# Moving the low halves of the expert weights from the vector engine to GpSimd in the attention pipeline

A Trainium2 kernel in raw Bass, reviewed for correctness before it was run.

## The reference

~~~python
import numpy as np
import jax
import jax.numpy as jnp
def _softmax(x, axis=-1):
    return jax.nn.softmax(x, axis=axis)
def _gelu(x):
    return jax.nn.gelu(x, approximate=True)
def _silu(x):
    return jax.nn.silu(x)
def _sigmoid(x):
    return jax.nn.sigmoid(x)
def _layernorm(x, axis=-1, eps=1e-05):
    m = jnp.mean(x, axis=axis, keepdims=True)
    v = jnp.var(x, axis=axis, keepdims=True)
    return (x - m) / jnp.sqrt(v + eps)
def _scatter_add(tgt, idx, src, axis=0):
    return tgt.at[idx].add(src)
def _segment_sum(src, seg, n):
    return jax.ops.segment_sum(src, seg, n)
kernel_name = 'mk_adaln_d1_jaxref_r8_807a4a'
def setup_inputs(seed: int=0):
    np.random.seed(seed)
    _w = jnp.asarray
    def _L0_attn_setup():
        import jax, jax.numpy as jnp
        import numpy as np
        NUM_HEADS = 16
        D_MODEL = 128
        D_K = D_MODEL // NUM_HEADS
        MAX_SEQ_LEN = 512
        ROPE_BASE = 10000.0
        BATCH = 2
        SEQ_LEN = 256
        def _rope_tables(seq_len, d_k, base=ROPE_BASE):
            theta = 1.0 / base ** (jnp.arange(0, d_k, 2, dtype=jnp.float32) / d_k)
            m = jnp.arange(seq_len, dtype=jnp.float32)
            m_theta = jnp.outer(m, theta)
            ang = jnp.concatenate([m_theta, m_theta], axis=-1)
            return (jnp.cos(ang), jnp.sin(ang))
        def _apply_rope(x, cos, sin):
            d2 = x.shape[-1] // 2
            x1, x2 = (x[..., :d2], x[..., d2:])
            x_flip = jnp.concatenate([-x2, x1], axis=-1)
            return x * cos + x_flip * sin
        key = jax.random.key(seed)
        kx, kq, kk, kv, ko = jax.random.split(key, 5)
        s = 1.0 / np.sqrt(D_MODEL)
        x = jax.random.normal(kx, (BATCH, SEQ_LEN, D_MODEL), dtype=jnp.float32)
        W_Q = jax.random.uniform(kq, (D_MODEL, D_MODEL), jnp.float32, -s, s)
        W_K = jax.random.uniform(kk, (D_MODEL, D_MODEL), jnp.float32, -s, s)
        W_V = jax.random.uniform(kv, (D_MODEL, D_MODEL), jnp.float32, -s, s)
        W_O = jax.random.uniform(ko, (D_MODEL, D_MODEL), jnp.float32, -s, s)
        return {'x': x, 'W_Q': W_Q, 'W_K': W_K, 'W_V': W_V, 'W_O': W_O}
    _L0_attn_in = _L0_attn_setup()
    def _L0_ffn_setup():
        import jax, jax.numpy as jnp
        import numpy as np
        E = 8
        K = 2
        key = jax.random.key(seed)
        ks = jax.random.split(key, 6)
        B, S, D, F = (4, 256, 128, 512)
        s_d = 1.0 / np.sqrt(D).astype(np.float32)
        s_f = 1.0 / np.sqrt(F).astype(np.float32)
        return {'x': jax.random.normal(ks[0], (B, S, D), jnp.float32), 'ln_w': jnp.ones((D,), jnp.float32), 'Wg': jax.random.normal(ks[1], (D, E), jnp.float32) * s_d, 'bg': jnp.zeros((E,), jnp.float32), 'W1a': jax.random.normal(ks[2], (E, D, F), jnp.float32) * s_d, 'b1a': jnp.zeros((E, F), jnp.float32), 'W1b': jax.random.normal(ks[3], (E, D, F), jnp.float32) * s_d, 'b1b': jnp.zeros((E, F), jnp.float32), 'W2': jax.random.normal(ks[4], (E, F, D), jnp.float32) * s_f, 'b2': jnp.zeros((E, D), jnp.float32)}
    _L0_ffn_in = _L0_ffn_setup()
    _L0_c = _w((lambda *s: np.random.randn(*s).astype(np.float32) * 0.05)(16, 128))
    _L0_wmod = _w((lambda *s: np.random.randn(*s).astype(np.float32) * 0.05)(128, 6 * 128) * 128 ** (-0.5))
    _d = {'L0_attn_x': _L0_attn_in['x'], 'L0_attn_W_Q': _L0_attn_in['W_Q'], 'L0_attn_W_K': _L0_attn_in['W_K'], 'L0_attn_W_V': _L0_attn_in['W_V'], 'L0_attn_W_O': _L0_attn_in['W_O'], 'L0_ffn_ln_w': _L0_ffn_in['ln_w'], 'L0_ffn_Wg': _L0_ffn_in['Wg'], 'L0_ffn_bg': _L0_ffn_in['bg'], 'L0_ffn_W1a': _L0_ffn_in['W1a'], 'L0_ffn_b1a': _L0_ffn_in['b1a'], 'L0_ffn_W1b': _L0_ffn_in['W1b'], 'L0_ffn_b1b': _L0_ffn_in['b1b'], 'L0_ffn_W2': _L0_ffn_in['W2'], 'L0_ffn_b2': _L0_ffn_in['b2'], 'L0_c': _L0_c, 'L0_wmod': _L0_wmod}
    _x0 = _d['L0_attn_x']
    _d['L0_attn_x'] = jax.random.normal(jax.random.fold_in(jax.random.key(seed), 1), (16, 256, 128), dtype=_x0.dtype)
    del _x0
    return _d
def reference(L0_attn_x, L0_attn_W_Q, L0_attn_W_K, L0_attn_W_V, L0_attn_W_O, L0_ffn_ln_w, L0_ffn_Wg, L0_ffn_bg, L0_ffn_W1a, L0_ffn_b1a, L0_ffn_W1b, L0_ffn_b1b, L0_ffn_W2, L0_ffn_b2, L0_c, L0_wmod):
    def _L0_attn_ref(x, W_Q, W_K, W_V, W_O):
        import jax, jax.numpy as jnp
        import numpy as np
        NUM_HEADS = 16
        D_MODEL = 128
        D_K = D_MODEL // NUM_HEADS
        MAX_SEQ_LEN = 512
        ROPE_BASE = 10000.0
        BATCH = 2
        SEQ_LEN = 256
        def _rope_tables(seq_len, d_k, base=ROPE_BASE):
            theta = 1.0 / base ** (jnp.arange(0, d_k, 2, dtype=jnp.float32) / d_k)
            m = jnp.arange(seq_len, dtype=jnp.float32)
            m_theta = jnp.outer(m, theta)
            ang = jnp.concatenate([m_theta, m_theta], axis=-1)
            return (jnp.cos(ang), jnp.sin(ang))
        def _apply_rope(x, cos, sin):
            d2 = x.shape[-1] // 2
            x1, x2 = (x[..., :d2], x[..., d2:])
            x_flip = jnp.concatenate([-x2, x1], axis=-1)
            return x * cos + x_flip * sin
        B, S, _ = x.shape
        def proj(W):
            y = jnp.einsum('bsd,ed->bse', x, W)
            return y.reshape(B, S, NUM_HEADS, D_K).transpose(0, 2, 1, 3)
        Q, K, V = (proj(W_Q), proj(W_K), proj(W_V))
        cos, sin = _rope_tables(S, D_K)
        Q = _apply_rope(Q, cos, sin)
        K = _apply_rope(K, cos, sin)
        scores = jnp.einsum('bhsd,bhtd->bhst', Q, K) / jnp.sqrt(jnp.float32(D_K))
        causal = jnp.tril(jnp.ones((S, S), dtype=bool))
        scores = jnp.where(causal[None, None], scores, -jnp.inf)
        attn = jax.nn.softmax(scores, axis=-1)
        out = jnp.einsum('bhst,bhtd->bhsd', attn, V)
        out = out.transpose(0, 2, 1, 3).reshape(B, S, D_MODEL)
        return jnp.einsum('bsd,ed->bse', out, W_O)
    def _L0_ffn_ref(x, ln_w, Wg, bg, W1a, b1a, W1b, b1b, W2, b2):
        import jax, jax.numpy as jnp
        import numpy as np
        E = 8
        K = 2
        B, S, D = x.shape
        eps = jnp.finfo(x.dtype).eps
        xn = x * jax.lax.rsqrt(jnp.mean(x * x, axis=-1, keepdims=True) + eps) * ln_w
        logits = xn @ Wg + bg
        vals, idx = jax.lax.top_k(logits, K)
        topk_w = jax.nn.softmax(vals, axis=-1)
        we = jnp.sum(jax.nn.one_hot(idx, E, dtype=x.dtype) * topk_w[..., None], axis=-2)
        T = B * S
        xf = xn.reshape(T, D)
        wef = we.reshape(T, E).T
        def step(acc, params):
            W1a_e, b1a_e, W1b_e, b1b_e, W2_e, b2_e, w_e = params
            a = xf @ W1a_e + b1a_e
            b = xf @ W1b_e + b1b_e
            y = jax.nn.silu(a) * b @ W2_e + b2_e
            return (acc + w_e[:, None] * y, None)
        out0 = jnp.zeros_like(xf)
        out, _ = jax.lax.scan(step, out0, (W1a, b1a, W1b, b1b, W2, b2, wef))
        return out.reshape(B, S, D)
    x = L0_attn_x
    mod = (_silu(L0_c) @ L0_wmod).reshape(L0_c.shape[0], 6, 1, -1)
    sa, ca, ga, sb, cb, gb = (mod[:, 0], mod[:, 1], mod[:, 2], mod[:, 3], mod[:, 4], mod[:, 5])
    ga = (2 * (ga >= 0) - 1) * jnp.maximum(jnp.abs(ga), 0.25)
    gb = (2 * (gb >= 0) - 1) * jnp.maximum(jnp.abs(gb), 0.25)
    h = _layernorm(x, axis=-1) * (1 + ca) + sa
    x = x + ga * _L0_attn_ref(h, L0_attn_W_Q, L0_attn_W_K, L0_attn_W_V, L0_attn_W_O)
    h = _layernorm(x, axis=-1) * (1 + cb) + sb
    x = x + gb * _L0_ffn_ref(h, L0_ffn_ln_w, L0_ffn_Wg, L0_ffn_bg, L0_ffn_W1a, L0_ffn_b1a, L0_ffn_W1b, L0_ffn_b1b, L0_ffn_W2, L0_ffn_b2)
    return x
_drawn_inputs = setup_inputs
def setup_inputs(seed=0):
    import zlib
    import numpy as np
    out = dict(_drawn_inputs(seed))
    spreads = {'L0_ffn_ln_w': (1.0, 0.2),
     'L0_ffn_bg': (0.0, 0.318),
     'L0_ffn_b1a': (0.0, 0.663),
     'L0_ffn_b1b': (0.0, 0.689),
     'L0_ffn_b2': (0.0, 0.438)}
    factors = {'L0_attn_W_Q': 8.0, 'L0_attn_W_K': 8.0, 'L0_attn_W_V': 3.501, 'L0_attn_W_O': 3.563}
    for name, (base, spread) in spreads.items():
        noise = np.random.default_rng([zlib.crc32(name.encode()), seed]).standard_normal(out[name].shape)
        drawn = base * np.exp(spread * noise) if base else spread * noise
        out[name] = jnp.asarray(drawn.astype(out[name].dtype))
    for name, factor in factors.items():
        out[name] = (out[name] * factor).astype(out[name].dtype)
    return out
~~~

## The kernel before

This version passed the check below.

Parts that the change does not touch are left out, as marked.

~~~python
from contextlib import ExitStack
import numpy as np
import concourse.bass as bass
from concourse import mybir
F32 = mybir.dt.float32
F16 = mybir.dt.float16
BF16 = mybir.dt.bfloat16
I32 = mybir.dt.int32
U32 = mybir.dt.uint32
ALU = mybir.AluOpType
ACT = mybir.ActivationFunctionType
AX = mybir.AxisListType
P = 128
B, S, D = 16, 256, 128
H, DK = 16, 8
E, K, F = 8, 2, 512
NS = S // P
HG = 4
SLOT = P // HG
FB = F // P
TS = 256
NT = (B * S * K + E * (TS - 1)) // TS
REGION = B * S + TS
ROWS = E * REGION + TS
ROWW = D + 4
W_IDX, W_WGT = D, D + 1
NOUT = B * S * K
CHUNK = F // NS
SM_SCALE = float(1.0 / np.sqrt(np.float32(DK)))
EPS_LN = 1e-5
EPS_RMS = float(np.finfo(np.float32).eps)
MASKED = -1e30
C_COS, C_SIN, C_E, C_BASE, C_TOK, C_POW, C_J = 0, 8, 16, 24, 32, 36, 40
# ... lines 34 to 47 left out
def build(nc, x_in, wq, wk, wv, wo, ln_w, wg, bg, w1a, b1a, w1b, b1b, w2, b2, c_in, wmod, const32,
          const16, constb, dummy_in, out):
    ctx = ExitStack()
    with ctx:
        def sb(name, shape, dt=F32):
            return ctx.enter_context(nc.sbuf_tensor(name, shape, dt))
        def sem(name):
            return ctx.enter_context(nc.semaphore(name))
        def steps(name, names):
            return Steps(sem(name), names)
        mod_rows = nc.dram_tensor("mod_rows", [B, 4 * D], F32).ap()
        rows = nc.dram_tensor("expert_rows", [ROWS, ROWW], F32).ap()
        outs = nc.dram_tensor("expert_outs", [NOUT, D], F32).ap()
# ... lines 61 to 164 left out
        banks = [ctx.enter_context(nc.psum_tensor(f"bank{i}", [P, 512], F32)) for i in range(8)]
        row_bank, col_bank = banks[0:2], banks[2:4]
        o_bank, chain_a, chain_b, tail_bank = banks[4:8]
        chain_a16, chain_b16 = chain_a[:].bitcast(F16), chain_b[:].bitcast(F16)
        consts_in = sem("consts_in")
        x_in0, x_in1 = sem("x_in0"), sem("x_in1")
        moe_consts_in = sem("moe_consts_in")
        dummies_out = sem("dummies_out")
        mod_out, gb_in = sem("mod_out"), sem("gb_in")
        init_vec, init_pool = sem("init_vec"), sem("init_pool")
        setup_pe = steps("setup_pe", "c_t w_t mod_t")
        setup_act = steps("setup_act", "silu b1 w_hi")
        setup_vec = steps("setup_vec", "w_lo scale shift copied abs_a abs_b sign_a sign_b sgn_a sgn_b gate_a gate_b plus1")
        wstage_in = [sem("wstage_in0"), sem("wstage_in1")]
        mod_in = [sem("mod_in0"), sem("mod_in1")]
        pad_in = [[[sem(f"pad_in{h}{p}{g}") for g in range(HG)] for p in range(2)] for h in range(2)]
        pe0 = steps("pe0", "x_t proj0 proj1 t0 t1")
        vecn = steps("vecn", "stats0 stats1 aggr0 aggr1 var xhat0 xhat1")
        pooln = steps("pooln", "rstd")
        vec0 = steps("vec0", "cos0 sin0a sin0b cos1 sin1a sin1b hi0 hi1 w_lo")
        act0 = steps("act0", "h32 h_hi v0 v1 khi0 khi1 w_hi ev0 ev1")
        pool0 = steps("pool0", "h_lo zero_m turn0 turn1 qlo0 klo0 qlo1 klo1")
        rows_ready, max_ready = sem("rows_ready"), sem("max_ready")
        vec1 = steps("vec1", "m0a m1a m0b m1b")
        pe1 = steps("pe1", "ta tb")
        act1 = steps("act1", "v_aug eva evb")
        cols_ready, probs_ready, probs_used, group_saved = sem("cols_ready"), sem("probs_ready"), sem("probs_used"), sem("group_saved")
        pe3a = steps("pe3a", "o0 o1 on_t wo")
        vec3a = steps("vec3a", "rs0 on0 rs1 on1 on_lo gated")
        act3a = steps("act3a", "on_hi")
        pool3a = steps("pool3a", "resid")
        pe3b = steps("pe3b", "xn_t logits")
        vec3b = steps("vec3b", "stats0 stats1 aggr0 aggr1 var xhat0 xhat1 ms xn0 xn1 logits max0 max1 idx0 idx1 idxf chosen member gap")
        act3b = steps("act3b", "sq0 sq1 xn_t xn_hi egap")
        pool3b = steps("pool3b", "rstd scaled shifted rms xn_lo")
        pe_rank = steps("pe_rank", "ranks")
        vec_place = steps("vec_place", "rank filled den w1 at w2 pos_f pos_i copy tok tok_on")
        sent = [sem("sent0"), sem("sent1")]
        table = sem("table")
        padded = sem("padded")
# ... lines 205 to 213 left out
        TABLE_STEPS = 18
        N_CONST = 14
        N_MOE_CONST = 3
        def number(n):
            return n // 2, n % 2, 2
        def pipeline(eng, iteration):
# ... lines 220 to 242 left out
        @block.sync
        def _(sp):
            sp.dma_start(c_sb[:], c_in).then_inc(consts_in, 16)
            sp.dma_start(ident32[:], const32[:, NC32:NC32 + P]).then_inc(consts_in, 16)
            sp.dma_start(wmod_sb[:], wmod).then_inc(consts_in, 16)
            sp.dma_start(c32[:], const32[:, 0:NC32]).then_inc(consts_in, 16)
            sp.dma_start(x_sb[:, 0:4, :], x_view[:, 0:4, :]).then_inc(x_in0, 16)
            for n, w in enumerate((wq, wk, wv, wo)):
                sp.dma_start(wraw[:, n, :], w).then_inc(consts_in, 16)
            sp.dma_start(c16[:], const16).then_inc(consts_in, 16)
            sp.dma_start(cb[:], constb).then_inc(consts_in, 16)
            sp.dma_start(wg_sb[:], wg).then_inc(consts_in, 16)
            sp.dma_start(x_sb[:, 4:, :], x_view[:, 4:, :]).then_inc(x_in1, 16)
            sp.wait_ge(mod_out, 16)
            def iteration(i, placing, routing, closing, s2, s1, s0, norm):
                if s0:
                    b = plus(i, 2)
                    m, par, _ = b
                    if due(vec0.after(plus(b, -2), "w_lo")):
                        sp.wait_ge(vec0.sem, vec0.after(plus(b, -2), "w_lo"))
                    sp.dma_start(wstage[:, par, 0, :], w1a_v[m, par]).then_inc(wstage_in[par], 16)
                    sp.dma_start(wstage[:, par, 1, :], w1b_v[m, par]).then_inc(wstage_in[par], 16)
                    sp.dma_start(wstage[:, par, 2, :].rearrange("p (c d) -> p c d", d=D), w2_v[m, par]).then_inc(wstage_in[par], 16)
                if s2:
                    m, par, _ = i
                    if due(pool3b.after(plus(i, -2), "shifted")):
                        sp.wait_ge(pool3b.sem, pool3b.after(plus(i, -2), "shifted"))
                    sp.dma_start(mod_b[:, par, :], mod_rows[bass.ds(times(i, 1), 1), :].broadcast_to([P, 4 * D])).then_inc(mod_in[par], 16)
                if s0:
                    b = plus(i, 2)
                    par = b[1]
                    sp.wait_ge(act0.sem, act0.after(b, "ev1"))
                    for half in range(2):
                        if due(times(plus(b, -2), H, 8 * (half + 1))):
                            sp.wait_ge(cols_ready, times(plus(b, -2), H, 8 * (half + 1)))
                        for g in range(HG):
                            at = slice(SLOT * g, SLOT * g + SLOT)
                            heads = k_pad[at, par, :, :].rearrange("p (j g) t -> p j g t", g=HG)[:, 2 * half:2 * half + 2, g, :]
                            sp.dma_start(heads, qk_t[at, par, HG + 2 * half:HG + 2 * half + 2, :]).then_inc(pad_in[half][par][g], 16)
            pipeline(sp, iteration)
            sp.wait_ge(cols_ready, B * H)
            sp.dma_start(gb_sb, mod_rows[:, 3 * D:].unsqueeze(0).broadcast_to([P, B, D])).then_inc(gb_in, 16)
            sp.wait_ge(table, TABLE_STEPS)
            for e in range(E):
                v = sp.value_load(tab_i[0:1, 0, e:e + 1], min_val=0, max_val=ROWS - TS)
                sp.dma_start(rows[bass.ds(v, TS), :].rearrange("(s p) w -> p s w", p=P), dummy_sb[:]).then_inc(padded, 16)
            sp.wait_ge(padded, 16 * E)
            sp.wait_ge(sent[0], 64 * B // 2)
            sp.wait_ge(sent[1], 64 * B // 2)
            sp.wait_ge(dummies_out, 16)
            def load(j):
# ... lines 294 to 296 left out
                v = sp.value_load(tile_row[0:1, bass.ds(times(j, 1), 1)], min_val=0, max_val=ROWS - TS)
                sp.dma_start(g_in[:, r, :, :], rows[bass.ds(v, TS), :].rearrange("(s p) w -> p s w", p=P)).then_inc(g_arrived[r], 16)
            in_fours(sp, 0, NT, load)
            for r in range(4):
# ... lines 301 to 311 left out
        def _(pool):
            nc.gpsimd.memset(k_pad[:, 0], 0.0).then_inc(init_pool, 1)
            nc.gpsimd.memset(k_pad[:, 1], 0.0).then_inc(init_pool, 1)
            nc.gpsimd.memset(v_aug[:], 0.0).then_inc(init_pool, 1)
            pool.wait_ge(init_pool, 3)
            nc.gpsimd.memset(v_aug[:, :, :, :, DK:DK + 1], 1.0).then_inc(init_pool, 1)
            nc.gpsimd.memset(send[:], 0.0).then_inc(init_pool, 1)
            pool.wait_ge(consts_in, 16 * N_CONST)
            pool.wait_ge(init_vec, 2)
            power = c32[:, C_POW:C_POW + NS]
            def send_rows(b, n):
                s, k = n // K, n % K
                pool.wait_ge(vec_place.sem, vec_place.after(b, "tok"))
                pool.nop(nofuse=True)
                pool.indirect_dma_start(out=rows, out_offset=bass.IndirectOffsetOnAxis(ap=pos_i[:, b[1], s, k:k + 1], axis=0),
                                        in_=send[:, b[1], k, s, :], in_offset=None).then_inc(sent[b[1]], 16)
            def iteration(i, placing, routing, closing, s2, s1, s0, norm):
                bn, b0, ba, bb, bs = plus(i, 3), plus(i, 2), plus(i, -1), plus(i, -2), plus(i, -3)
                if s0:
                    pool.wait_ge(act0.sem, act0.after(b0, "h_hi"))
                    nc.gpsimd.tensor_tensor(ht_lo[:], ht32[:], ht_hi[:], ALU.subtract).then_inc(pool0.sem, 1)
                    if due(pe1.after(plus(b0, -2), "tb")):
                        pool.wait_ge(pe1.sem, pe1.after(plus(b0, -2), "tb"))
                    pool.nop(nofuse=True)
                    nc.gpsimd.memset(qk_tok[:, b0[1], :, 0:H, 3 * DK:3 * DK + 1], 0.0).then_inc(pool0.sem, 1)
                if routing:
                    par = bb[1]
                    pool.wait_ge(vec3b.sem, vec3b.after(bb, "var"))
                    nc.gpsimd.tensor_tensor(rstd3[:], ve3[:], power, ALU.pow).then_inc(pool3b.sem, 1)
                    pool.wait_ge(vec3b.sem, vec3b.after(bb, "xhat1"))
                    nc.gpsimd.tensor_tensor(h_s[:], xhat3[:], mod_b[:, par, 2 * D:3 * D].unsqueeze(1).broadcast_to([P, NS, D]), ALU.mult).then_inc(pool3b.sem, 1)
                    pool.wait_ge(pool3b.sem, pool3b.after(bb, "scaled"))
                    nc.gpsimd.tensor_tensor(h_m[:], h_s[:], mod_b[:, par, D:2 * D].unsqueeze(1).broadcast_to([P, NS, D]), ALU.add).then_inc(pool3b.sem, 1)
                if s0:
                    add_turned(b0, 0)
                    add_turned(b0, 1)
                if routing:
                    pool.wait_ge(vec3b.sem, vec3b.after(bb, "ms"))
                    nc.gpsimd.tensor_tensor(rms[:], ms[:], power, ALU.pow).then_inc(pool3b.sem, 1)
                if s0:
                    low_parts(b0, 0)
                    low_parts(b0, 1)
                if placing:
                    send_rows(bs, 0)
                if closing:
                    pool.wait_ge(vec3a.sem, vec3a.after(ba, "gated"))
                    xs = x_sb[:, bass.ds(times(ba, NS), NS), :]
                    nc.gpsimd.tensor_tensor(xs, xs, gated[:], ALU.add).then_inc(pool3a.sem, 1)
                if placing:
                    send_rows(bs, 1)
                if norm:
                    pool.wait_ge(vecn.sem, vecn.after(bn, "var"))
                    nc.gpsimd.tensor_tensor(rstd0[:], ve0[:], power, ALU.pow).then_inc(pooln.sem, 1)
                if placing:
                    send_rows(bs, 2)
                if routing:
                    pool.wait_ge(act3b.sem, act3b.after(bb, "xn_hi"))
                    words = send[:, bb[1], 0, :, 0:D].bitcast(F16)
                    nc.gpsimd.tensor_tensor(words[:, :, D:2 * D], xn[:], words[:, :, 0:D], ALU.subtract).then_inc(pool3b.sem, 1)
                if placing:
                    send_rows(bs, 3)
            def add_turned(b, s):
                pool.wait_ge(vec0.sem, vec0.after(b, f"sin{s}b"))
                nc.gpsimd.tensor_tensor(turned[:, s], turn_c[:, s], turn_s[:, s], ALU.add).then_inc(pool0.sem, 1)
            def low_parts(b, s):
                slots = qk_tok[:, b[1], s].rearrange("p h (c w) -> p h c w", w=DK)
                pool.wait_ge(vec0.sem, vec0.after(b, f"hi{s}"))
                nc.gpsimd.tensor_tensor(slots[:, 0:H, 1, :], turned[:, s, 0:H], slots[:, 0:H, 0, :], ALU.subtract).then_inc(pool0.sem, 1)
                pool.wait_ge(act0.sem, act0.after(b, f"khi{s}"))
                nc.gpsimd.tensor_tensor(slots[:, H:, 2, :], turned[:, s, H:], slots[:, H:, 0, :], ALU.subtract).then_inc(pool0.sem, 1)
            pipeline(pool, iteration)
            def scatter(j):
                r = j[1]
                pool.wait_ge(act_y, times(j, NS, NS))
                pool.nop(nofuse=True)
                for s in range(NS):
                    pool.indirect_dma_start(out=outs, out_offset=bass.IndirectOffsetOnAxis(ap=g_in[:, r, s, W_IDX:W_IDX + 1].bitcast(I32), axis=0),
                                            in_=y_sb[:, r, s, :], in_offset=None, bounds_check=NOUT - 1, oob_is_err=False).then_inc(y_sent[r], 16)
            in_fours(pool, 0, NT, scatter)
            def finish(n):
                m, r, _ = n
                pool.wait_ge(y_back[r], times((m, 0, 1), 16, 16))
                if due(times(plus(n, -2), 1, 1)):
                    pool.wait_ge(vec_gate, times(plus(n, -2), 1, 1))
                nc.gpsimd.tensor_tensor(ysum[:, r % 2], y_in[:, r, :, 0, :], y_in[:, r, :, 1, :], ALU.add).then_inc(pool_sum, 1)
            in_fours(pool, 0, B, finish)
        @block.scalar
        def _(act):
# ... lines 400 to 409 left out
            act.wait_ge(setup_pe.sem, 2)
            nc.scalar.activation(w_hi[:], banks[2][:].rearrange("p (n d) -> p n d", d=D), ACT.Copy).then_inc(setup_act.sem, 1)
            act.wait_ge(setup_vec.sem, len(setup_vec.names))
            act.dma_start(mod_rows, mod_sb[:]).then_inc(mod_out, 16)
            act.wait_ge(consts_in, 16 * N_CONST)
            act.dma_start(rows[E * REGION:, :].rearrange("(s p) w -> p s w", p=P), dummy_sb[:]).then_inc(dummies_out, 16)
            act.wait_ge(init_pool, 4)
            def iteration(i, placing, routing, closing, s2, s1, s0, norm):
                b0, b1, ba, bb = plus(i, 2), plus(i, 1), plus(i, -1), plus(i, -2)
                for k in range(H):
# ... lines 420 to 428 left out
                    if s1:
                        if k == 2:
                            act.wait_ge(act0.sem, act0.after(b1, "v1"))
                            nc.scalar.activation(v_aug[:, b1[1], :, :, 0:DK], v_sb[:, b1[1]].rearrange("p s (h w) -> p s h w", w=DK), ACT.Copy).then_inc(act1.sem, 1)
                        if k == 9:
                            save_queries(b1, 0)
                    if s0:
                        if k == 0:
                            act.wait_ge(pe0.sem, pe0.after(b0, "x_t"))
                            at = bass.ds(times(b0, 1), 1)
                            nc.scalar.activation(ht32[:], chain_a[:, 0:S], ACT.Identity, scale=scale_in[:, at], bias=shift_in[:, at]).then_inc(act0.sem, 1)
                            nc.scalar.activation(ht_hi[:], chain_a[:, 0:S], ACT.Identity, scale=scale_in[:, at], bias=shift_in[:, at]).then_inc(act0.sem, 1)
                        if k in (3, 4):
                            t = k - 3
                            act.wait_ge(pe0.sem, pe0.after(b0, f"proj{t}"))
                            nc.scalar.activation(v_sb[:, b0[1], t, :], (chain_b, chain_a)[t][:, 2 * D:3 * D], ACT.Copy).then_inc(act0.sem, 1)
                        if k in (7, 8):
                            t = k - 7
                            act.wait_ge(pool0.sem, pool0.after(b0, f"turn{t}"))
                            slots = qk_tok[:, b0[1], t].rearrange("p h (c w) -> p h c w", w=DK)
                            nc.scalar.activation(slots[:, H:, 0:2, :], turned[:, t, H:].unsqueeze(2).broadcast_to([P, H, 2, DK]), ACT.Copy).then_inc(act0.sem, 1)
                        if k == 9:
                            act.wait_ge(wstage_in[b0[1]], times((b0[0], 0, 1), 48, 48))
                            nc.scalar.activation(we_hi[:, :, bass.ds(times(b0, CHUNK), CHUNK)], wstage[:, b0[1]], ACT.Copy).then_inc(act0.sem, 1)
                        if k in (10, 12):
                            t = (k - 10) // 2
                            act.wait_ge(pe0.sem, pe0.after(b0, f"t{t}"))
                            half = (chain_a16, chain_b16)[t]
                            nc.scalar.activation(qk_t[:, b0[1], :, P * t:P * t + P], half.rearrange("p (j t) -> p j t", t=P), ACT.Copy).then_inc(act0.sem, 1)
                    if closing and k == 6:
                        act.wait_ge(pe3a.sem, pe3a.after(ba, "on_t"))
# ... lines 460 to 502 left out
            def tile(j, more=True):
                e = act.value_load(tile_e[0:1, bass.ds(times(j, 1), 1)], min_val=0, max_val=E - 1)
                for f in range(FB):
                    act.wait_ge(pe_ab, times(j, FB, f + 1))
                    if due(times(plus(j, -1), FB, f + 1)):
                        act.wait_ge(vec_h, times(plus(j, -1), FB, f + 1))
                    nc.scalar.activation(silu_a[:, f], banks[f][:, 0:TS], ACT.Silu, bias=b1_sb[:, 0, bass.ds(e * FB + f, 1)]).then_inc(act_silu, 1)
                    if f == 2 and more:
                        save_x(plus(j, 1))
# ... lines 512 to 529 left out
        def _(vec):
# ... lines 531 to 533 left out
            vec.wait_ge(setup_act.sem, 3)
            nc.vector.tensor_tensor(w_lo[:], banks[2][:].rearrange("p (n d) -> p n d", d=D), w_hi[:], ALU.subtract).then_inc(setup_vec.sem, 1)
            vec.wait_ge(setup_pe.sem, 3)
            nc.vector.tensor_scalar(scale_in[:], banks[1][:, B:2 * B], 1.0, None, ALU.add).then_inc(setup_vec.sem, 1)
            nc.vector.tensor_copy(shift_in[:], banks[1][:, 0:B]).then_inc(setup_vec.sem, 1)
            nc.vector.tensor_copy(mod_sb[:], banks[3][0:B, :]).then_inc(setup_vec.sem, 1)
            gate = mod_sb[:].rearrange("p (g d) -> p g d", d=D)
            vec.wait_ge(setup_vec.sem, 4)
            for n, g in ((0, 0), (1, 3)):
                nc.vector.tensor_scalar(square[0:B, n, :], gate[:, g], -1.0, None, ALU.mult).then_inc(setup_vec.sem, 1)
            vec.wait_ge(setup_vec.sem, 6)
            for n, g in ((0, 0), (1, 3)):
                nc.vector.scalar_tensor_tensor(out=gated[0:B, n, :], in0=gate[:, g], scalar=0.25, in1=square[0:B, n, :], op0=ALU.max, op1=ALU.max).then_inc(setup_vec.sem, 1)
            for n, g in ((0, 0), (1, 3)):
                nc.vector.tensor_scalar(h_s[0:B, n, :], gate[:, g], 0.0, 2.0, ALU.is_ge, ALU.mult).then_inc(setup_vec.sem, 1)
            vec.wait_ge(setup_vec.sem, 10)
            for n, g in ((0, 0), (1, 3)):
                nc.vector.scalar_tensor_tensor(out=gate[:, g], in0=h_s[0:B, n, :], scalar=-1.0, in1=gated[0:B, n, :], op0=ALU.add, op1=ALU.mult).then_inc(setup_vec.sem, 1)
            nc.vector.tensor_scalar(gate[:, 2], gate[:, 2], 1.0, None, ALU.add).then_inc(setup_vec.sem, 1)
            vec.wait_ge(consts_in, 16 * N_CONST)
            nc.vector.tensor_copy(filled[:], c32[:, C_BASE:C_BASE + E]).then_inc(init_vec, 1)
            nc.vector.tensor_copy(tok[:].rearrange("p k s -> p (k s)"), c32[:, C_TOK:C_TOK + K * NS]).then_inc(init_vec, 1)
            cos = c32[:, C_COS:C_COS + 8].rearrange("p (s w) -> p s w", w=DK // 2)
            sin = c32[:, C_SIN:C_SIN + 8].rearrange("p (s w) -> p s w", w=DK // 2)
            def low_weights(b):
                at = bass.ds(times(b, CHUNK), CHUNK)
                vec.wait_ge(act0.sem, act0.after(b, "w_hi"))
                nc.vector.tensor_tensor(we_lo[:, :, at], wstage[:, b[1]], we_hi[:, :, at], ALU.subtract).then_inc(vec0.sem, 1)
            def moments(b, vecs, st, mv, ve):
                for s in range(NS):
                    nc.vector.bn_stats(st[:, s], x_sb[:, bass.ds(times(b, NS, s), 1), :].rearrange("p o d -> p (o d)")).then_inc(vecs.sem, 1)
                vec.wait_ge(vecs.sem, vecs.after(b, "stats1"))
                vec.nop(nofuse=True)
                for s in range(NS):
                    nc.vector.bn_aggr(mv[:, s], st[:, s]).then_inc(vecs.sem, 1)
                vec.wait_ge(vecs.sem, vecs.after(b, "aggr1"))
                nc.vector.tensor_scalar(ve[:], mv[:, :, 1], EPS_LN, None, ALU.add).then_inc(vecs.sem, 1)
            def normed(b, vecs, pools, mv, rstd, xhat):
                vec.wait_ge(pools.sem, pools.after(b, "rstd"))
                for s in range(NS):
                    nc.vector.tensor_scalar(xhat[:, s], x_sb[:, bass.ds(times(b, NS, s), 1), :].rearrange("p o d -> p (o d)"),
                                            mv[:, s, 0:1], rstd[:, s:s + 1], ALU.subtract, ALU.mult).then_inc(vecs.sem, 1)
            def turn(b, s):
                qk = (chain_b, chain_a)[s][:, 0:2 * D].rearrange("p (h w) -> p h w", w=DK)
                w = DK // 2
                vec.wait_ge(act0.sem, act0.after(b, f"v{s}"))
                halves = (chain_b, chain_a)[s][:, 0:2 * D].rearrange("p (h w) -> p h w", w=w)
                nc.vector.tensor_tensor(turn_c[:, s].rearrange("p h (u w) -> p (h u) w", w=w), halves,
                                        cos[:, s].unsqueeze(1).broadcast_to([P, 4 * H, w]), ALU.mult).then_inc(vec0.sem, 1)
                sn = sin[:, s].unsqueeze(1).broadcast_to([P, 2 * H, w])
                nc.vector.scalar_tensor_tensor(out=turn_s[:, s, :, 0:w], in0=qk[:, :, w:], scalar=-1.0, in1=sn, op0=ALU.mult, op1=ALU.mult).then_inc(vec0.sem, 1)
                nc.vector.tensor_tensor(turn_s[:, s, :, w:], qk[:, :, 0:w], sn, ALU.mult).then_inc(vec0.sem, 1)
            def high_queries(b, s):
                vec.wait_ge(pool0.sem, pool0.after(b, f"turn{s}"))
                slots = qk_tok[:, b[1], s].rearrange("p h (c w) -> p h c w", w=DK)
                nc.vector.tensor_copy(slots[:, 0:H, 0:3:2, :], turned[:, s, 0:H].unsqueeze(2).broadcast_to([P, H, 2, DK])).then_inc(vec0.sem, 1)
            def max_of(b, k):
                vec.wait_ge(rows_ready, times(b, H, k + 1))
# ... lines 592 to 604 left out
            def low_out(b):
                vec.wait_ge(act3a.sem, act3a.after(b, "on_hi"))
                nc.vector.tensor_tensor(on_lo[:], tail_bank[:, 0:S], on_hi[:], ALU.subtract).then_inc(vec3a.sem, 1)
            def gate_out(b):
                m, par, _ = b
# ... lines 610 to 620 left out
            def route(b, part):
# ... lines 622 to 634 left out
                if part == 2:
# ... lines 636 to 641 left out
                    nc.vector.tensor_tensor(member[:], chosen[:, :, 0], chosen[:, :, 1], ALU.add).then_inc(vec3b.sem, 1)
                    nc.vector.tensor_tensor(gap[:], top[:, :, 1], top[:, :, 0], ALU.subtract).then_inc(vec3b.sem, 1)
            def place(b, k):
                to_send = send[:, b[1]]
# ... lines 646 to 660 left out
                if k == 4:
                    vec.wait_ge(vec_place.sem, vec_place.after(b, "at"))
                    nc.vector.tensor_tensor(to_send[:, 1, :, W_WGT], to_send[:, 0, :, W_WGT], egap[:], ALU.mult).then_inc(vec_place.sem, 1)
                    nc.vector.tensor_reduce(pos_f[:], at_e[:], AX.X, ALU.add).then_inc(vec_place.sem, 1)
# ... lines 665 to 669 left out
                    nc.vector.tensor_copy(to_send[:, :, :, W_IDX].bitcast(I32), tok[:]).then_inc(vec_place.sem, 1)
                if k == 9:
                    vec.wait_ge(vec_place.sem, vec_place.after(b, "tok"))
                    nc.vector.tensor_scalar(tok[:], tok[:], float(S * K), None, ALU.add).then_inc(vec_place.sem, 1)
            def iteration(i, placing, routing, closing, s2, s1, s0, norm):
                bn, b0, b1, ba, bb, bs = plus(i, 3), plus(i, 2), plus(i, 1), plus(i, -1), plus(i, -2), plus(i, -3)
                for k in range(H):
                    if s1:
                        max_of(b1, k)
                        if k == 7:
                            place_max(b1, 0)
                    if placing:
                        place(bs, k)
                    if s0:
                        if k in (5, 6):
                            turn(b0, k - 5)
                        if k in (7, 8):
                            high_queries(b0, k - 7)
                        if k == 13:
                            low_weights(b0)
                    if closing:
                        if k == 2:
                            divide(ba, 0)
                        if k == 4:
                            divide(ba, 1)
                        if k == 7:
                            low_out(ba)
                        if k == 9:
                            gate_out(ba)
                    if norm:
                        if k == 11:
                            if isinstance(bn[0], int) and times(bn, 1) == 0:
                                vec.wait_ge(x_in0, 16)
                            if isinstance(bn[0], int) and times(bn, 1) == 2:
                                vec.wait_ge(x_in1, 16)
                            moments(bn, vecn, st0, mv0, ve0)
                        if k == 12:
                            normed(bn, vecn, pooln, mv0, rstd0, xhat0)
                    if routing:
                        if k == 0:
                            vec.wait_ge(pool3a.sem, pool3a.after(bb, "resid"))
                            moments(bb, vec3b, st3, mv3, ve3)
                        if k == 3:
                            normed(bb, vec3b, pool3b, mv3, rstd3, xhat3)
                        if k == 7:
                            mean_square(bb)
                        if k == 9:
                            scale_norm(bb)
                        if k >= 13:
                            route(bb, k - 13)
                if s1:
                    place_max(b1, 1)
            vec.wait_ge(moe_consts_in, 16 * N_MOE_CONST)
            pipeline(vec, iteration)
            base, iota_j = c32[:, C_BASE:C_BASE + E], c32[:, C_J:C_J + NT + 1]
            vec.wait_ge(vec_place.sem, vec_place.after(number(B - 1), "tok_on"))
            nc.vector.tensor_copy(tab_i[:, 0], filled[:]).then_inc(table, 1)
            vec.wait_ge(table, 1)
            nc.vector.scalar_tensor_tensor(out=tab[:, 0], in0=filled[:], scalar=float(TS - 1), in1=base, op0=ALU.add, op1=ALU.subtract).then_inc(table, 1)
            vec.wait_ge(table, 2)
            nc.vector.tensor_copy(tab_i[:, 1], tab[:, 0]).then_inc(table, 1)
# ... lines 731 to 744 left out
            nc.vector.tensor_tensor(cmp_j[:], cmp_j[:], tab[:, 1].unsqueeze(1).broadcast_to([P, NT + 1, E]), ALU.mult).then_inc(table, 1)
            vec.wait_ge(table, 10)
            nc.vector.tensor_reduce(tj[:, 1], cmp_j[:], AX.X, ALU.add).then_inc(table, 1)
            vec.wait_ge(table, 11)
            nc.vector.tensor_tensor(tj[:, 2], iota_j, tj[:, 1], ALU.subtract).then_inc(table, 1)
            vec.wait_ge(table, 12)
            nc.vector.tensor_scalar(tj[:, 3], tj[:, 0], float(REGION), None, ALU.mult).then_inc(table, 1)
            vec.wait_ge(table, 13)
            nc.vector.scalar_tensor_tensor(out=tj[:, 4], in0=tj[:, 2], scalar=float(TS), in1=tj[:, 3], op0=ALU.mult, op1=ALU.add).then_inc(table, 1)
            vec.wait_ge(table, 14)
            nc.vector.tensor_scalar(tj[:, 4], tj[:, 4], float(E * REGION), None, ALU.min).then_inc(table, 1)
            vec.wait_ge(table, 15)
            nc.vector.tensor_copy(tile_row[:], tj[:, 4]).then_inc(table, 1)
            vec.wait_ge(table, 16)
            nc.vector.tensor_scalar(tj[:, 0], tj[:, 0], float(E - 1), None, ALU.min).then_inc(table, 1)
            vec.wait_ge(table, 17)
            nc.vector.tensor_copy(tile_e[:], tj[:, 0]).then_inc(table, 1)
            vec.wait_ge(table, TABLE_STEPS)
            vec.wait_ge(vec0.sem, vec0.after(number(B - 1), "w_lo"))
            def low(j, f):
                vec.wait_ge(act_hh, times(j, FB, f + 1))
                nc.vector.tensor_tensor(hl[:, j[1] % 2, f], h32[:, f], hh[:, j[1] % 2, f], ALU.subtract).then_inc(vec_hl, 1)
            def tile(j):
                e = vec.value_load(tile_e[0:1, bass.ds(times(j, 1), 1)], min_val=0, max_val=E - 1)
                for f in range(FB):
                    vec.wait_ge(act_silu, times(j, FB, f + 1))
                    nc.vector.scalar_tensor_tensor(out=h32[:, f], in0=banks[f][:, TS:2 * TS], scalar=b1_sb[:, 1, bass.ds(e * FB + f, 1)],
                                                   in1=silu_a[:, f], op0=ALU.add, op1=ALU.mult).then_inc(vec_h, 1)
                    if f:
                        low(j, f - 1)
                low(j, FB - 1)
            def bias_out(j):
                e = vec.value_load(tile_e[0:1, bass.ds(times(j, 1), 1)], min_val=0, max_val=E - 1)
                vec.wait_ge(pe_y, times(j, 1, 1))
                if due(times(plus(j, -2), NS, NS)):
                    vec.wait_ge(act_y, times(plus(j, -2), NS, NS))
                y = (o_bank, tail_bank)[j[1] % 2]
                nc.vector.tensor_tensor(yb[:, j[1] % 2], y[:, 0:NS * D].rearrange("p (s d) -> p s d", d=D),
                                        b2_sb[:, bass.ds(e, 1), :].broadcast_to([P, NS, D]), ALU.add).then_inc(vec_y, 1)
            def tile_and_last(j):
                tile(j)
# ... lines 786 to 790 left out
            def finish(n):
                m, r, _ = n
                vec.wait_ge(pool_sum, times(n, 1, 1))
                nc.vector.tensor_tensor(ygate[:, r % 2], ysum[:, r % 2], gb_sb[:, bass.ds(times(n, 1), 1), :].broadcast_to([P, NS, D]), ALU.mult).then_inc(vec_gate, 1)
                vec.wait_ge(vec_gate, times(n, 1, 1))
                if due(times((m, 0, 1), 16)):
                    vec.wait_ge(out_done[r], times((m, 0, 1), 16))
                nc.vector.tensor_tensor(res[:, r], ygate[:, r % 2], x_sb[:, bass.ds(times(n, NS), NS), :], ALU.add).then_inc(vec_res, 1)
            in_fours(vec, 0, B, finish)
        @block.tensor
        def _(pe):
# ... lines 802 to 821 left out
            def project(b, s):
                at = slice(P * s, P * s + P)
                o = (chain_b, chain_a)[s][:, 0:3 * D]
                halves(o, ht_hi[:, at], ht_lo[:, at], w_hi[:, 0:3, :].rearrange("p n d -> p (n d)"), w_lo[:, 0:3, :].rearrange("p n d -> p (n d)")).then_inc(pe0.sem, 1)
            def turn_tile(b, s):
                o = (chain_a16, chain_b16)[s]
# ... lines 828 to 860 left out
            def values(b, k):
# ... lines 862 to 867 left out
                mm(o_bank[at, 0:S], v_aug[:, par, 0, k, :], probs[:, k % 4, 0:S], start=True, stop=False, skip_group_check=True)
                mm(o_bank[at, P:S], v_aug[:, par, 1, k, :], probs[:, k % 4, S:], start=False, stop=True, skip_group_check=True).then_inc(probs_used, 1)
            def out_rows(b, s):
                if s == 0:
# ... lines 872 to 879 left out
            def ranks(b):
# ... lines 881 to 885 left out
                mm(tail_bank[:, 2 * E:3 * E], ones16, member[:, 1], start=False, stop=True, skip_group_check=True).then_inc(pe_rank.sem, 1)
            def iteration(i, placing, routing, closing, s2, s1, s0, norm):
                b0, b1, ba, bb, bs = plus(i, 2), plus(i, 1), plus(i, -1), plus(i, -2), plus(i, -3)
                for k in range(H):
# ... lines 890 to 1042 left out
_INS = ['L0_attn_x', 'L0_attn_W_Q', 'L0_attn_W_K', 'L0_attn_W_V', 'L0_attn_W_O', 'L0_ffn_ln_w', 'L0_ffn_Wg', 'L0_ffn_bg',
        'L0_ffn_W1a', 'L0_ffn_b1a', 'L0_ffn_W1b', 'L0_ffn_b1b', 'L0_ffn_W2', 'L0_ffn_b2', 'L0_c', 'L0_wmod']
def kernel(**inputs):
# ... lines 1046 to 1054 left out
    for name, a in named:
        arrays[f"in_{name}_dram"] = a
        args.append(nc.dram_tensor(f"in_{name}_dram", a.shape, _mybir.dt.from_np(a.dtype), kind="ExternalInput").ap())
    o = nc.dram_tensor("out_0_dram", (B, S, D), F32, kind="ExternalOutput").ap()
# ... lines 1059 to 1062 left out
~~~

## The change

The vector engine carries most of the per-block work, so the subtraction that forms the low part of each staged expert-weight chunk is handed to GpSimd, at the end of its iteration. The step `w_lo` moves from the `vec0` counter to the end of `pool0`, and the sync engine waits on the new counter before it refills a staging buffer. The freed place in the vector schedule goes to the next block's normalisation, which moves from k = 12 to k = 13 so that the reciprocal deviation from GpSimd has longer to arrive.

~~~diff
--- before.py
+++ after.py
@@ -180,11 +180,11 @@
         pad_in = [[[sem(f"pad_in{h}{p}{g}") for g in range(HG)] for p in range(2)] for h in range(2)]
         pe0 = steps("pe0", "x_t proj0 proj1 t0 t1")
         vecn = steps("vecn", "stats0 stats1 aggr0 aggr1 var xhat0 xhat1")
         pooln = steps("pooln", "rstd")
-        vec0 = steps("vec0", "cos0 sin0a sin0b cos1 sin1a sin1b hi0 hi1 w_lo")
+        vec0 = steps("vec0", "cos0 sin0a sin0b cos1 sin1a sin1b hi0 hi1")
         act0 = steps("act0", "h32 h_hi v0 v1 khi0 khi1 w_hi ev0 ev1")
-        pool0 = steps("pool0", "h_lo zero_m turn0 turn1 qlo0 klo0 qlo1 klo1")
+        pool0 = steps("pool0", "h_lo zero_m turn0 turn1 qlo0 klo0 qlo1 klo1 w_lo")
         rows_ready, max_ready = sem("rows_ready"), sem("max_ready")
         vec1 = steps("vec1", "m0a m1a m0b m1b")
         pe1 = steps("pe1", "ta tb")
         act1 = steps("act1", "v_aug eva evb")
@@ -257,10 +257,10 @@
             def iteration(i, placing, routing, closing, s2, s1, s0, norm):
                 if s0:
                     b = plus(i, 2)
                     m, par, _ = b
-                    if due(vec0.after(plus(b, -2), "w_lo")):
-                        sp.wait_ge(vec0.sem, vec0.after(plus(b, -2), "w_lo"))
+                    if due(pool0.after(plus(b, -2), "w_lo")):
+                        sp.wait_ge(pool0.sem, pool0.after(plus(b, -2), "w_lo"))
                     sp.dma_start(wstage[:, par, 0, :], w1a_v[m, par]).then_inc(wstage_in[par], 16)
                     sp.dma_start(wstage[:, par, 1, :], w1b_v[m, par]).then_inc(wstage_in[par], 16)
                     sp.dma_start(wstage[:, par, 2, :].rearrange("p (c d) -> p c d", d=D), w2_v[m, par]).then_inc(wstage_in[par], 16)
                 if s2:
@@ -369,8 +369,12 @@
                     words = send[:, bb[1], 0, :, 0:D].bitcast(F16)
                     nc.gpsimd.tensor_tensor(words[:, :, D:2 * D], xn[:], words[:, :, 0:D], ALU.subtract).then_inc(pool3b.sem, 1)
                 if placing:
                     send_rows(bs, 3)
+                if s0:
+                    at = bass.ds(times(b0, CHUNK), CHUNK)
+                    pool.wait_ge(act0.sem, act0.after(b0, "w_hi"))
+                    nc.gpsimd.tensor_tensor(we_lo[:, :, at], wstage[:, b0[1]], we_hi[:, :, at], ALU.subtract).then_inc(pool0.sem, 1)
             def add_turned(b, s):
                 pool.wait_ge(vec0.sem, vec0.after(b, f"sin{s}b"))
                 nc.gpsimd.tensor_tensor(turned[:, s], turn_c[:, s], turn_s[:, s], ALU.add).then_inc(pool0.sem, 1)
             def low_parts(b, s):
@@ -554,12 +558,8 @@
             nc.vector.tensor_copy(filled[:], c32[:, C_BASE:C_BASE + E]).then_inc(init_vec, 1)
             nc.vector.tensor_copy(tok[:].rearrange("p k s -> p (k s)"), c32[:, C_TOK:C_TOK + K * NS]).then_inc(init_vec, 1)
             cos = c32[:, C_COS:C_COS + 8].rearrange("p (s w) -> p s w", w=DK // 2)
             sin = c32[:, C_SIN:C_SIN + 8].rearrange("p (s w) -> p s w", w=DK // 2)
-            def low_weights(b):
-                at = bass.ds(times(b, CHUNK), CHUNK)
-                vec.wait_ge(act0.sem, act0.after(b, "w_hi"))
-                nc.vector.tensor_tensor(we_lo[:, :, at], wstage[:, b[1]], we_hi[:, :, at], ALU.subtract).then_inc(vec0.sem, 1)
             def moments(b, vecs, st, mv, ve):
                 for s in range(NS):
                     nc.vector.bn_stats(st[:, s], x_sb[:, bass.ds(times(b, NS, s), 1), :].rearrange("p o d -> p (o d)")).then_inc(vecs.sem, 1)
                 vec.wait_ge(vecs.sem, vecs.after(b, "stats1"))
@@ -684,10 +684,8 @@
                         if k in (5, 6):
                             turn(b0, k - 5)
                         if k in (7, 8):
                             high_queries(b0, k - 7)
-                        if k == 13:
-                            low_weights(b0)
                     if closing:
                         if k == 2:
                             divide(ba, 0)
                         if k == 4:
@@ -702,9 +700,9 @@
                                 vec.wait_ge(x_in0, 16)
                             if isinstance(bn[0], int) and times(bn, 1) == 2:
                                 vec.wait_ge(x_in1, 16)
                             moments(bn, vecn, st0, mv0, ve0)
-                        if k == 12:
+                        if k == 13:
                             normed(bn, vecn, pooln, mv0, rstd0, xhat0)
                     if routing:
                         if k == 0:
                             vec.wait_ge(pool3a.sem, pool3a.after(bb, "resid"))
@@ -759,9 +757,8 @@
             nc.vector.tensor_scalar(tj[:, 0], tj[:, 0], float(E - 1), None, ALU.min).then_inc(table, 1)
             vec.wait_ge(table, 17)
             nc.vector.tensor_copy(tile_e[:], tj[:, 0]).then_inc(table, 1)
             vec.wait_ge(table, TABLE_STEPS)
-            vec.wait_ge(vec0.sem, vec0.after(number(B - 1), "w_lo"))
             def low(j, f):
                 vec.wait_ge(act_hh, times(j, FB, f + 1))
                 nc.vector.tensor_tensor(hl[:, j[1] % 2, f], h32[:, f], hh[:, j[1] % 2, f], ALU.subtract).then_inc(vec_hl, 1)
             def tile(j):
~~~

## The check

The check is the build for the chip, then a run in the instruction-level simulator with its race detector on. The run must end, and the outputs must be finite and agree with the reference within bounds. The ways it can end:

A. it passes
B. a data race: two accesses to the same memory (SBUF, PSUM or DRAM) that nothing orders, a PSUM bank conflict among them
C. a semaphore race: a wait that different increments can meet, or an increment or clear that is not ordered with a wait and can change what the wait sees
D. deadlock or hang: instructions wait on each other for ever, whether the build finds the cycle, the simulator stops, or the run times out
E. NaN or inf turns up in an output or on the way
F. wrong values: finite, but they differ from the reference by more than the check allows
G. a read of memory that was never written or still holds another tile's data, or an access out of bounds
H. the build refuses the kernel: no space, an operand or instruction that the hardware rules do not allow, or a check of the builder such as low-precision accumulation
I. the chip stops the program with an error

## The review, before the run

**Step counts.** `pool0` now has nine names. The program order is h_lo, zero_m, turn0, turn1, qlo0, klo0, qlo1, klo1, and then the new subtraction at the end of `iteration`, so it matches the names. `vec0` drops to eight: three per `turn`, twice, and one per `high_queries`, twice. Waits built with `after` rescale by themselves. A left-out line that named `vec0`'s `w_lo` would have to appear in the diff. Each counter still has one incrementing engine, so no foreign increment can satisfy a wait.

**wstage refill.** SP fills `wstage[:, par]` for block b after `pool0.after(plus(b, -2), "w_lo")`, which for block 2 is 9. That increment belongs to the subtraction itself. The subtraction waited for `act0.after(b0, "w_hi")`, the seventh of nine, so the scalar engine's read of the same staging half is finished too. Safe.

**RAW into the subtraction.** `w_hi` waits for 48 per refill on `wstage_in`, so GpSimd sees both the DMA data and `we_hi` through one wait. Safe.

**Deadlock.** GpSimd blocks at its iteration's end until the scalar engine passes k = 9. That point needs turn0, turn1, the staging DMA and the PE's queries of the same iteration, and GpSimd has already issued its own part. SP's wait refers to two iterations back. `normed` at k = 13 needs `pooln` rstd, which GpSimd issues before `send_rows(bs, 2)` and the new wait. That rstd needs only `var` from k = 11. No cycle.

**Later normed.** `xhat0`, `mv0` and `rstd0` are single buffers. The earlier `turn` wait on `act0` v0 already puts the PE's read of the old `xhat0` behind the vector engine. The next consumer is the following iteration's transpose. Safe.

**Operands.** Output and in1 use a register offset `times(b0, CHUNK)` on GpSimd. The residual add there already uses `bass.ds(times(ba, NS), NS)`. An fp32 operand minus a 16-bit one, written as 16-bit, is what `low_parts` already runs on this engine. No PSUM operand is involved. The 16 chunks of 256 are disjoint and cover E·F = 4096. Numerics are unchanged.

**Least trusted place: the last w_lo.** The vector engine's `vec.wait_ge(vec0.sem, vec0.after(number(B - 1), "w_lo"))` is gone, and no visible wait asks for `pool0` = 144. Block 14's step is covered by block 15's later waits on the same counter. Block 15's step is followed by no other `pool0` increment. `we_lo` chunk 15 belongs to expert 7 and is read by the PE in the expert phase.

What remains is a transitive chain. Block 15 is `b0` at i = 13. GpSimd then runs its routing steps and residual for later iterations, up to block 15's. The vector engine waits for those (`pool3a` resid, `pool3b` rstd), builds the table, and the readers of `tile_e` and `tile_row` come after `table`. GpSimd instructions finish in order: each core goes through its share in sequence, and an instruction completes only when all eight cores have. A later increment therefore implies that w_lo has landed.

The same chain covers any expert-phase buffer that may share space with `wstage`. If the detector counts an engine's completions in order, this is clean. If it credits only the exact increment waited for, it reports a race here.

One sign may favour the first reading, if no left-out line waits for the fifth increment. The `send` memset is the fifth `init_pool` increment, while the scalar engine waits for only 4 and later works with `send`. The old wait on the vector engine's own counter followed `vec.wait_ge(table, TABLE_STEPS)`, so it was redundant under in-order completion.

Chances: A 70%, B 22%, C 2%, D 2%, E 0.5%, F 1.5%, G 0.5%, H 1%, I 0.5%.

Forecast: A.

## The result

The version passed the check.

## Which parts matter

Each of these was run through the same check:

- the change without its part at lines 261 to 262 (from `if due(vec0.after(plus(b, -2), "w_lo")):`) of the kernel before: was refused by the build ("ValueError: 'w_lo' is not in list /   line 223, in pipeline: one(i) /   line 221, in one: iteration(number(i), *(0 <= i + n < B for n in (-3, -2, -1, 0, 1, 2, 3)))")
- the change without its part at lines 373 to 373 (from `def add_turned(b, s):`) of the kernel before: deadlocked ("DeadlockException: Deadlock detected! / simulate(): machine quiescent with 28 timeline(s) still parked — deadlock: /   core 0 I-1522: parked on SemWait { wait: SyncWait { sync_type: semaphore, id: 132, ant_name: Some("pe0"), wait_mode: sem_ge_imm, wait_value: Some(10), wait_reg: None }, receive_overhead_ns: 8 }")
- the change without its part at lines 558 to 561 (from `def low_weights(b):`) of the kernel before: passed the check

## Why

**Step counts.** `after` goes by a name's position in the list, so the number of increments per block must equal the number of names.
- `pool0` now has nine names. GpSimd issues h_lo, zero_m, turn0, turn1, qlo0, klo0, qlo1, klo1, and then the new subtraction at the end of `iteration`, in list order.
- `vec0` has eight names against eight increments: three per `turn` and one per `high_queries`, each called twice.

**What a missing ninth increment does.** The run without the GpSimd subtraction deadlocked, with a waiter parked on `pe0` at 10. `pe0` has five names, so 10 is `t1` of block 1.
- This fits the counts. GpSimd reaches 8 in block 0 and 16 after block 1, while `klo1` of block 1 is 9 + 8 = 17.
- The next increment would be `h_lo` of block 2. GpSimd issues it only after `act0.after(b0, "h_hi")` for that block.
- In code order the scalar engine reaches that `h_hi` only after k = 12 of block 1, where it waits for `t1`.
- That the PE itself waits for `klo1` before `t1` stands in left-out lines and is inferred.

**Moving the name and its users together.** With SP's old lines kept, the build refused with `'w_lo' is not in list`. A wait that still looks the name up on the old counter is caught at build time; an increment left on the old counter would not be caught by that lookup. The old `vec.wait_ge(vec0.sem, vec0.after(number(B - 1), "w_lo"))` would have met the same lookup (not run).

**Staging reuse.** SP refills `wstage[:, par]` only after `sp.wait_ge(pool0.sem, pool0.after(plus(b, -2), "w_lo"))`. That increment sits on the last reader. This reader had waited for `act0.after(b0, "w_hi")`, which covers the scalar engine's read and, through `wstage_in`, the DMA's write.

**Place in the iteration.** The scalar engine writes `w_hi` at k = 9, after waiting for `turn0` and `turn1` at k = 7 and 8. GpSimd issues both before its new wait. Had the subtraction stood ahead of `add_turned`, GpSimd would wait for `w_hi` while the scalar engine, earlier in its own order, waits for `turn0`: a deadlock (not run).

**Normalisation at k = 13.** `normed` waits for `pooln`'s `rstd`. GpSimd issues it before the new wait, once the vector engine has given `var` at k = 11. The vector steps that GpSimd waits for before that point and whose place is printed, such as `sin1b`, `hi1` and `vec3b`'s `xhat1`, come at k ≤ 8; `mean_square` and `gate_out`, whose bodies are left out and which by their names give `ms` and `gated`, are called at k = 7 and 9. No cycle closes. The old `xhat0` is free by then, because `turn` waited for `act0` `v0` and `v1`, which follow the transpose and the projections in `pe0`.

**The last `w_lo`.** Block 15 is `b0` at i = 13. No printed wait asks for its `pool0` value of 144. Later GpSimd increments, up to `resid` of block 15 at i = 16 and `rstd` at i = 17, are waited for by the vector engine before it builds the table. That leads to the expert phase only if a later GpSimd increment implies the earlier write.

**Not settled.** The check accepted the dropped final wait, which agrees with this chain. The PE's waits in the expert phase are left out, so a more direct order may exist there. The move to k = 13 and the dropped wait were not run alone. Leaving the definition of `low_weights` in place also passed, as expected for a function that nothing calls.

## On a chip

The pass does not show that the change gains time: the Trainium skill's "GPSIMD Engine Reference" puts two-input elementwise work at about half the vector engine's speed and says that the two share SBUF interfaces. As far as the printed lines show, the order of the last `w_lo` rests on later GpSimd increments; that page says an instruction completes only when all eight cores have finished, which supports the chain, but nothing shown tests it on a chip.

## The review in hindsight

The forecast was right. It rested on the argument that the last `w_lo` is covered by a "transitive chain", which the pass agrees with but does not prove: block 15 is `b0` at i = 13, and GpSimd increments of later iterations are waited for before the table is built. The count of nine names against nine increments was also right, and the deadlock in the run without the subtraction shows how much hangs on it.

One support was thinner than it was put. The `send` memset was offered as a sign of how the detector counts, with the scalar engine said to work with `send` later. No printed line shows the scalar engine writing `send`; GpSimd's read of `words[:, :, 0:D]` after `xn_hi` only suggests it.

The 22% left on B was a fair price for the unprinted PE waits and for not knowing how the detector counts completions.

## What to carry to other kernels

When a step moves from one engine's counter to another's, recount names against increments on both counters, check that list order equals program order, and move every wait with it. Here one missing increment deadlocked the run, and one forgotten user of the old name stopped the build. When a wait is dropped, look for the later increments of the same engine that still lead to the reader, above all for the last trip, whose step no following trip repeats. Check also that such an increment implies the earlier write: DMAs issued from one engine do not complete in order, so a later DMA's increment need not.
